# A change to a kernel

A Trainium2 kernel in raw Bass. Each change is traced through the code before it is run; then its result is given, and at the end why.

## The inputs

From the reference program:

~~~python
kernel_name = 'mk_seq_postln_d1_jaxref_r8_8279a6'
~~~

The reference program's inputs, by name, type and shape:

~~~text
L0_attn_hidden_states: float32 [8, 512, 256]
L0_attn_Wq: float32 [256, 256]
L0_attn_Wk: float32 [256, 256]
L0_attn_Wv: float32 [256, 256]
L0_attn_Wo: float32 [256, 256]
L0_attn_Wg1: float32 [8, 256]
L0_attn_Wg2: float32 [256, 8]
L0_attn_o_norm_weight: float32 [8]
L0_ffn_shared_w1: float32 [2, 256, 176]
L0_ffn_shared_b1: float32 [2, 176]
L0_ffn_shared_w2: float32 [2, 176, 256]
L0_ffn_shared_b2: float32 [2, 256]
L0_ffn_routed_w1: float32 [16, 256, 176]
L0_ffn_routed_b1: float32 [16, 176]
L0_ffn_routed_w2: float32 [16, 176, 256]
L0_ffn_routed_b2: float32 [16, 256]
L0_ffn_centroids: float32 [16, 256]
L0_ffn_bias: float32 [16]
~~~

## The kernel

This version passes the check below. Parts that the changes do not touch are left out, as marked.

~~~python
import struct
from contextlib import ExitStack
import concourse.bass as bass
from concourse import mybir
from concourse.alu_op_type import AluOpType as ALU
ACT = mybir.ActivationFunctionType
AX = mybir.AxisListType
F32 = mybir.dt.float32
F16 = mybir.dt.float16
BF16 = mybir.dt.bfloat16
I32 = mybir.dt.int32
P = 128
B, S, D = 8, 512, 256
H, HD = 32, 8
CHUNK, TOPK = 32, 4
NCH = S // CHUNK
NT = S // P
KT = D // P
CPT = P // CHUNK
KORDER = (0, 1, 3, 2)
HG = 4
NG = H // HG
SLOTS = 4
HW = 64
CR = SLOTS * HD
QW = D + D + D + HD
NE, NS, DF, KR = 16, 2, 176, 4
FS, FR = NS * DF, NE * DF
NSH = 3
CHUNKS = [(0, P), (P, P), (2 * P, FS - 2 * P)] + [(FS + P * i, P) for i in range(FR // P)]
NC = len(CHUNKS)
SCALE = HD ** -0.5
BIG = 1e30
PAD = -3e38
CHOSEN = 3e38
TOPW = NCH + 5
UNIT = 2.0 ** 15
OFF = 2.0 ** 15
ROOT = 0x5F3759DF
MOFF = {3: 0, 2: 512, 0: 896, 1: 1024}
POFF = {0: 0, 1: 512, 3: 896, 2: 1024}
SW = 1280
NU = 5
TU = NG * NU
RING = 2
PAIRS = ((0, 1, 0, 1, 0), (2, 1, 0, 2, 1), (0, 1, 2, 0, 1), (2, 0, 1, 2, 1))
BACK = ((2, 2, 2, 2, 2), (3, 3, 3, 3, 3), (3, 2, 4, 3, 3), (3, 3, 3, 3, 2))
C_FIRST, C_TOPK, C_MAX, C_BIAS = (0, 3), (3, 11), (11, 23), (23, 25)
MAX_STEPS = 2
MU = TU // MAX_STEPS
MC = (C_MAX[1] - C_MAX[0]) // MAX_STEPS
DEALT = [(c, part) for c in range(MC) for part in range(7)]
def dealt(u):
    return DEALT[u * len(DEALT) // MU:(u + 1) * len(DEALT) // MU]
C_ID, C_COS, C_SIN, C_AVG, C_BM, C_GM, C_SM, C_ONW, C_RB, C_B1 = 0, 128, 144, 160, 164, 180, 244, 308, 309, 325
C_W = C_B1 + NC
H_ID, H_IND, H_SM, H_RST = 0, 128, 192, 256
H_W = H_RST + H * CPT * (2 + 3 + 4)
G_ID, G_CQ, G_W = 0, 128, 384
ROW_G1 = 64
GRING = 4
R_SEL, R_MAX = CR, CR + NCH
UNITS2 = struct.unpack("f", struct.pack("ee", UNIT, UNIT))[0]
def gate_pieces(c):
    f0 = (c - NSH) * P
    cut = min(P, DF - f0 % DF)
    return [(0, cut, f0 // DF)] + ([(cut, P, f0 // DF + 1)] if cut < P else [])
def gates_landed(m, c):
    g = m * (NC - NSH) + c - NSH
    return sum(len(gate_pieces(NSH + n % (NC - NSH))) for n in range(g % GRING, g + 1, GRING))
GP = 2 * NE + NS
def build(nc, xT_d, x_d, wa_d, wg2_d, wo_d, w1_d, w2_d, cent_d, b2_d, cf_d, ch_d, cg_d, out_d, gates_d, rows_d):
    with ExitStack() as ctx:
        def sb(name, shape, dt=F32):
            return ctx.enter_context(nc.sbuf_tensor(name, shape, dt))
        def sem(name):
            return ctx.enter_context(nc.semaphore(name))
        W1 = sb("W1", [P, 2, KT, FS + FR], F16)
        W2 = sb("W2", [P, 2, NC, D], F16)
        WA = sb("WA", [P, KT, QW])
        WO = sb("WO", [P, KT, D])
        CENT = sb("CENT", [P, 2, KT, NE], F16)
        WG2 = sb("WG2", [P, D])
        CF = sb("CF", [P, C_W])
        CH = sb("CH", [P, H_W], F16)
        CG = sb("CG", [P, G_W], BF16)
        xT = sb("xT", [P, KT, S])
        UK = sb("UK", [P, 6144])
        UQ = sb("UQ", [P, HG * SW])
        EK = UK[:, 0:4096].bitcast(F16).rearrange("p (t h w) -> p t h w", t=NT, h=H)
        rot = UK[:, 4096:6144].rearrange("p (t c) -> p t c", t=NT)
        EQ = UQ[:, 0:4096].bitcast(F16).rearrange("p (t h w) -> p t h w", t=NT, h=H)
        PT = (UK[:, 0:HG * SW].rearrange("p (h w) -> p h w", h=HG),
              UQ[:, :].rearrange("p (h w) -> p h w", h=HG))
        ropeb = sb("ropeb", [P, 2 * D])
        KB = ropeb[:, :].rearrange("p (k d) -> p k d", k=KT)
# ... lines 97 to 100 left out
        eg = qT[:, :, :].rearrange("p k s -> p (k s)").rearrange("p (t d) -> p t d", t=NT)
        gmask = sb("gmask", [P, H, NCH])
        flag = sb("flag", [P, 3, H * NCH], F16)
        negm = flag[:, 0, 0:2 * NT * H].bitcast(F32).rearrange("p (t h) -> p t h", t=NT)
        stage_sel = (flag[:, 1:3, :], gmask[:, :, :].rearrange("p h n -> p (h n)").bitcast(F16).rearrange("p (q s) -> p q s", q=2))
# ... lines 106 to 108 left out
        rep = sb("rep", [P, H, TOPW])
        cbias = sb("cbias", [P, NT, H, NCH], F16)
        qET = sb("qET", [P, H // 2, S], F16)
        qf = qET[:, :, :].rearrange("p a s -> p (a s)").bitcast(F32)
        aT = qf[:, 0:1024].rearrange("p (k s) -> p k s", k=KT)
        kz = sb("kz", [P, H // 2, S], F16)
        CM = sb("CM", [P, H, SW // CHUNK])
        cmf = CM[:, :, :].rearrange("p h c -> p (h c)")
# ... lines 117 to 127 left out
        CENTF = er[:, 0:KT, :]
# ... lines 129 to 134 left out
        GR = sb("GR", [P, S])
# ... lines 136 to 140 left out
        hr = sb("hr", [P, 2, S])
        B2F = hr[0:GP, 0, 0:D]
        hp = sb("hp", [P, 2, 2, S], F16)
        PS = ctx.enter_context(nc.psum_tensor("PS", [P, 8, 512], F32))
        PSH = PS[:, :, :].bitcast(F16)
        BK_H, BK_Y = (4, 5), 6
        BK_PV, BK_OT = 4, 5
        ident = CF[:, C_ID:C_ID + P]
        cos = CF[:, C_COS:C_COS + 16].rearrange("p (t f) -> p t f", t=NT)
        sin = CF[:, C_SIN:C_SIN + 16].rearrange("p (t f) -> p t f", t=NT)
        avg = CF[:, C_AVG:C_AVG + CPT]
        bmask = CF[:, C_BM:C_BM + 16]
        gm_c = CF[:, C_GM:C_GM + 64].rearrange("p (t n) -> p t n", t=NT)
        sm_c = CF[:, C_SM:C_SM + 64].rearrange("p (t n) -> p t n", t=NT)
        onw = CF[:, C_ONW:C_ONW + 1]
        rbias = CF[:, C_RB:C_RB + NE]
        b1 = CF[:, C_B1:C_B1 + NC]
        identh = CH[:, H_ID:H_ID + P]
        ind = CH[:, H_IND:H_IND + 64].rearrange("p (t n) -> p t n", t=NT)
        inner = (None,) + tuple(CH[:, H_RST + o:H_RST + o + H * CPT * n] for o, n in ((0, 2), (H * CPT * 2, 3), (H * CPT * 5, 4)))
        sm_h = CH[:, H_SM:H_SM + 64].rearrange("p (t n) -> p t n", t=NT)
        identb = CG[:, G_ID:G_ID + P]
        causal_q = CG[:, G_CQ:G_CQ + 2 * P]
        s_const = sem("s_const")
        s_small = sem("s_small")
        s_w = [sem(f"s_w{n}") for n in range(4)]
        s_init = sem("s_init")
        s_one = sem("s_one")
        act_w = sem("act_w")
        dve_w = sem("dve_w")
        s_xT = sem("s_xT")
        s_x = sem("s_x")
        s_out = sem("s_out")
        pe_proj = sem("pe_proj")
        dve_rope = sem("dve_rope")
        act_v = sem("act_v")
        act_e = sem("act_e")
# ... lines 178 to 184 left out
        pe_ek = sem("pe_ek")
        act_kz = sem("act_kz")
        pe_eq = sem("pe_eq")
        act_eq = sem("act_eq")
        pe_mx = sem("pe_mx")
        dve_cm = sem("dve_cm")
        dve_sel = sem("dve_sel")
# ... lines 192 to 196 left out
        act_neg = sem("act_neg")
        s_rows = sem("s_rows")
        pe_g1 = sem("pe_g1")
        act_g1 = sem("act_g1")
# ... lines 201 to 236 left out
        def settled_wait(eng, which, count):
            if not isinstance(count, int):
                count = eng.to_reg(count)
                eng.wait_ge(s_one, 1)
            eng.wait_ge(which, count)
        block = ctx.enter_context(nc.Block())
        N_CONST, N_SMALL = 4, 5
        @block.sync
        def _(sp):
            sp.sem_inc(s_out, 16)
            sp.dma_start(xT[:, :, :], xT_d[0:1].rearrange("o (k p) s -> p (o k) s", p=P)).then_inc(s_xT, 16)
            for dst, src in ((WA[:, :, :], wa_d.rearrange("(k p) n -> p k n", p=P)),
                             (CF[:, :], cf_d), (CH[:, :], ch_d), (CG[:, :], cg_d)):
                sp.dma_start(dst, src).then_inc(s_const, 16)
            w1_v = w1_d.rearrange("(k p) n -> k p n", p=P)
            w2_v = w2_d.rearrange("(c p) n -> p c n", p=P)
            k0f = kz[:, :, :].rearrange("p a s -> p (a s)").bitcast(F32)
            sp.dma_start(UK[:, 0:FS + FR], w1_v[0]).then_inc(s_w[0], 16)
            sp.dma_start(UQ[:, 0:FS + FR], w1_v[1]).then_inc(s_w[1], 16)
            for dst, src in ((WG2[0:HD, :], wg2_d), (WG2[ROW_G1:ROW_G1 + HD, :], wg2_d), (B2F, b2_d),
                             (WO[:, :, :], wo_d.rearrange("(k p) n -> p k n", p=P)),
                             (CENTF[:, :, :], cent_d.rearrange("(k p) n -> p k n", p=P))):
                sp.dma_start(dst, src).then_inc(s_small, 16)
            sp.dma_start(qf[:, 0:13 * D].rearrange("p (c n) -> p c n", n=D), w2_v[:, 0:13]).then_inc(s_w[2], 16)
            sp.dma_start(k0f[:, 0:12 * D].rearrange("p (c n) -> p c n", n=D), w2_v[:, 13:NC]).then_inc(s_w[3], 16)
            def load_xT(b):
                sp.dma_start(xT[:, :, :], xT_d[bass.ds(b, 1)].rearrange("o (k p) s -> p (o k) s", p=P)).then_inc(s_xT, 16)
            def load_x(b):
                settled_wait(sp, pool_v, (b + 1) * NG + 1)
                sp.dma_start(x[:, :, :], x_d[bass.ds(b, 1)].rearrange("o (t p) d -> p (o t) d", p=P)).then_inc(s_x, 16)
            def store(b):
                settled_wait(sp, dve_out, (b + 1) * NT)
                sp.dma_start(out_d[bass.ds(b, 1)].rearrange("o (t p) d -> p (o t) d", p=P), x1n[:, :, :]).then_inc(s_out, 16)
            def selection_out(b):
                for n in range(2):
                    sp.wait_ge(act_sel, 2 * b + n + 1)
                    sp.dma_start(rows_d[16 * n:16 * n + 16].rearrange("(q h) n s -> (h n) q s", q=2), stage_sel[n]).then_inc(s_sel, 16)
            def bias_rows(b):
                sp.wait_ge(s_sel, 32 * (b + 1))
                sp.wait_ge(pe_mx, (b + 1) * TU + 1)
                for e in range(2):
                    r = 64 * e + R_SEL
                    sp.dma_start(qET[r:r + NCH, :, :], rows_d.rearrange("(a e) n s -> e n a s", e=2)[e]).then_inc(s_rows, 16)
                sp.wait_ge(act_neg, 2 * (b + 1))
                for e in range(2):
                    r = 64 * e + R_MAX
                    sp.dma_start(qET[r:r + 1, :, :], negT[e::2, :]).then_inc(s_rows, 16)
            def spread_gates(m):
                sp.wait_ge(act_gF, m + 1)
                sp.dma_start(gates_d[m % 2], gF[:, :]).then_inc(s_gd, 16)
                sp.wait_ge(s_gd, 16 * m + 16)
                for c in range(NSH, NC):
                    if m < B - 1 and c == C_MAX[0] + 7:
                        selection_out(m + 1)
                    g = m * (NC - NSH) + c - NSH
                    if g >= GRING:
                        sp.wait_ge(dve_h, g - GRING + 2)
                    for p0, p1, e in gate_pieces(c):
                        sp.dma_start(gB[p0:p1, g % GRING, :], gates_d[m % 2, e:e + 1, :].to_broadcast([p1 - p0, S])
                                     ).then_inc(s_gB[g % GRING], 16)
            sp.wait_ge(pe_g1, 1)
            load_xT(1)
            selection_out(0)
            bias_rows(0)
            load_x(0)
            for b in range(1, B):
                if b < B - 1:
                    sp.wait_ge(pe_g1, b + 1)
                    load_xT(b + 1)
                spread_gates(b - 1)
                bias_rows(b)
                store(b - 1)
                load_x(b)
            spread_gates(B - 1)
            store(B - 1)
            sp.wait_ge(s_out, 16 * B + 16)
        @block.tensor
        def _(pe):
            for credit in (pe_km, pe_gate, pe_mx, pe_oT):
                pe.sem_inc(credit, 1)
            pe.sem_inc(pe_y, 2)
            pe.sem_inc(pe_pv, 2)
            pe.wait_ge(s_const, 16 * N_CONST)
            def project_v(b, j):
                if j == 0:
                    pe.wait_ge(s_xT, 16 * b + 16)
                for k in range(KT):
                    pe.matmul(PS[:, BK_Y + j // 2, (j % 2) * D:(j % 2 + 1) * D], xT[:, k, j * P:(j + 1) * P],
                              WA[:, k, 2 * D:3 * D], start=(k == 0), stop=(k == KT - 1))
            def project_qk(b, j):
                for k in range(KT):
                    mm = pe.matmul(PS[:, j, :], xT[:, k, j * P:(j + 1) * P], WA[:, k, 0:2 * D],
                                   start=(k == 0), stop=(k == KT - 1))
                mm.then_inc(pe_proj, 1)
            def project(b, first, last):
                for j in range(first, last):
                    project_v(b, j)
                    project_qk(b, j)
            def rank_rows(b):
                pe.wait_ge(act_v, 2 * b + 2)
                for k in range(KT):
                    for r, t in ((0, 0), (ROW_G1, D)):
                        mm = pe.matmul(PS[r:r + HD, BK_Y, 0:D], WA[:, k, 3 * D:QW], xT[:, k, t:t + D], start=(k == 0),
                                       stop=(k == KT - 1), tile_position=(0, r))
                mm.then_inc(pe_g1, 1)
            def transpose_q(b, first, last):
                for m in range(KT):
                    for j in range(first, last):
                        mm = pe.transpose(PS[:, m, j * P:(j + 1) * P], rot[:, j, m * P:(m + 1) * P], ident)
                    if last == NT:
                        mm.then_inc(pe_qT, 1)
            def chunk_means(b, first, last):
                for j in range(first, last):
                    for m in range(KT):
                        mm = pe.matmul(PS[:, BK_Y + 1, D + m * NCH + j * CPT:D + m * NCH + (j + 1) * CPT],
                                       rot[:, j, D + m * P:D + (m + 1) * P], avg, start=True, stop=True)
                if last == NT:
                    mm.then_inc(pe_km, 1)
            def chunk_gates(b):
                pe.wait_ge(act_qT, (b + 1) * KT)
                pe.wait_ge(dve_kb, (b + 1) * KT)
                for j, bank in ((1, 3), (2, 0), (3, 1)):
                    for m in range(KT):
                        mm = pe.matmul(PS[:, bank, m * D:(m + 1) * D], qT[:, m, j * P:(j + 1) * P], KB[:, m, :],
                                       start=True, stop=True)
                    mm.then_inc(pe_gate, 1)
            def stack(E, bank, g, done):
                for j in range(NT):
                    for pr in range(2):
                        mm = pe.transpose(PSH[:, bank, pr * S + j * P:pr * S + (j + 1) * P],
                                          E[:, j, bass.ds(g * HG + 2 * pr, 2), :].rearrange("p h w -> p (h w)"), identh)
                mm.then_inc(done, 1)
            def max_unit(g, r, d):
# ... lines 370 to 372 left out
                    tiles = [(pair, 3, 0)]
                elif d < HG:
                    tiles = [(pair, 2, 0), (pair, 0, 3 * P)]
                else:
                    tiles = [(g * 2, 1, 0), (g * 2 + 1, 1, 2 * P)]
                for half in range(2):
                    if d < 2:
                        pe.matmul(PS[:, r + half, 3 * P:4 * P], identb, causal_q[:, 0:P], start=True, stop=False,
                                  skip_group_check=True)
                    elif d < HG:
                        pe.matmul(PS[:, r + half, 2 * P:4 * P], identb, causal_q, start=True, stop=False,
                                  skip_group_check=True)
                    else:
                        pe.matmul(PS[:, r + half, :].rearrange("p (a c) -> p a c", a=2)[:, :, P:2 * P], identb,
                                  causal_q.rearrange("p (a c) -> p a c", a=2), start=True, stop=False,
                                  skip_group_check=True)
                for a, t, o in tiles:
                    for half in range(2):
                        rows, w = slice(64 * half, 64 * half + 64), P * (t + 1)
                        mm = pe.matmul(PS[:, r + half, o:o + w], qET[rows, a, t * P:(t + 1) * P], kz[rows, a, 0:w],
                                       start=False, stop=True, skip_group_check=True, tile_position=(64 * half, 0))
                mm.then_inc(pe_mx, 1)
            def key_unit(g, r, d):
                r = (0, 2, BK_Y)[r]
                pair = g * 2 + d % 2
                if d < 2:
                    tiles = [(pair, 0, 0)]
                elif d < HG:
                    tiles = [(pair, 1, 0), (pair, 3, 3 * P)]
                else:
                    tiles = [(g * 2, 2, 0), (g * 2 + 1, 2, 2 * P)]
                for a, t, o in tiles:
                    for half in range(2):
                        rows, w = slice(64 * half, 64 * half + 64), S - P * t
                        mm = pe.matmul(PS[:, r + half, o:o + w], kz[rows, a, t * P:(t + 1) * P], qET[rows, a, t * P:S],
                                       start=True, stop=True, tile_position=(64 * half, 0))
                mm.then_inc(pe_sc, 1)
            def x1_transpose(m):
                pe.wait_ge(dve_ln, (m + 1) * NT)
                for k in range(KT):
                    for j in range(NT):
                        mm = pe.transpose(PS[:, 4 + k, j * P:(j + 1) * P], x1n[:, j, k * P:(k + 1) * P], ident)
                    mm.then_inc(pe_x1T, 1)
            def router(m):
                pe.wait_ge(dve_z, 2 * m + 1)
                pe.wait_ge(act_x1T, (m + 1) * KT)
                pe.wait_ge(dve_x1T, (m + 1) * KT)
                pe.wait_ge(act_g1, min(m + 2, B) if isinstance(m, int) else m + 2)
                for j in range(NT):
                    for n, (k, a, c) in enumerate((k, a, c) for k in range(KT) for a, c in ((0, 0), (0, 1), (1, 0))):
                        mm = pe.matmul(PS[:, BK_Y, j * NE:(j + 1) * NE], x1T[:, a, k, j * P:(j + 1) * P], CENT[:, c, k, :],
                                       start=(n == 0), stop=(n == 3 * KT - 1))
                mm.then_inc(pe_rt, 1)
            def gate_rows(m):
                settled_wait(pe, dve_g, m + 1)
                for j in range(NT):
                    mm = pe.transpose(PS[0:NE, BK_Y, j * P:(j + 1) * P], gat[:, j, :], ident)
                mm.then_inc(pe_gF, 1)
                for j in range(NT):
                    mm = pe.transpose(PSH[0:GP, BK_Y + 1, j * P:(j + 1) * P], gsp[:, j, :], identh)
                mm.then_inc(pe_gT, 1)
            def open_outputs(m):
                pe.wait_ge(act_gF, m + 1)
                pe.wait_ge(act_gT, m + 1)
                for j in range(NT):
                    for e in range(2):
                        pe.matmul(PS[:, BK_Y + j // 2, (j % 2) * D:(j % 2 + 1) * D], gTp[:, j * P:(j + 1) * P], B2[:, e, :],
                                  start=(j % 2 == 0 and e == 0), stop=False, skip_group_check=True)
            def hidden_cols(c):
                return CHUNKS[c] if isinstance(c, int) else (FS + (c - NSH) * P, P)
            def up(m, c, part):
                f0, w = hidden_cols(c)
                if part == 0:
                    pe.wait_ge(act_h, m * NC + c + 1)
                for n in (2 * part, 2 * part + 1):
                    k, (a, e) = n // 3, ((0, 0), (0, 1), (1, 0))[n % 3]
                    mm = pe.matmul(PS[0:w, BK_H[c % 2], :], W1[:, a, k, bass.ds(f0, w)], x1T[:, e, k, :],
                                   start=(n == 0), stop=(n == 5))
                if part == 2:
                    mm.then_inc(pe_h, 1)
            def down(m, c, slot, j):
                w = hidden_cols(c)[1]
                if j == 0:
                    pe.wait_ge(pool_hp, m * NC + c + 3)
                for a, e in ((0, 0), (0, 1), (1, 0)):
                    last = isinstance(c, int) and c == NC - 1 and (a, e) == (1, 0)
                    mm = pe.matmul(PS[:, BK_Y + j // 2, (j % 2) * D:(j % 2 + 1) * D], hp[0:w, slot, a, j * P:(j + 1) * P],
                                   W2[0:w, e, bass.ds(c, 1), :].rearrange("p o n -> p (o n)"), start=False, stop=last,
                                   skip_group_check=True)
                if j == NT - 1:
                    mm.then_inc(pe_y, 1)
            def turn(b, m, more):
# ... lines 465 to 495 left out
                for i in range(NG // 2):
                    for u in range(2):
# ... lines 498 to 502 left out
                        if u == 0:
                            pe.wait_ge(pool_e, (b + 1) * NT + 1)
                        pe.wait_ge(act_kz, n + 1)
                        stack(EK, 2, i * 2 + u, pe_ek)
                        pe.wait_ge(act_eq, n + 1)
                        stack(EQ, 3, i * 2 + u, pe_eq)
                        if m is not None:
                            for j in range(NT):
# ... lines 511 to 524 left out
                for i in range(MAX_STEPS):
                    for u in range(MU):
                        if u == 1 and i == 0:
                            pe.wait_ge(act_kz, (b + 1) * NG + 1)
                            pe.wait_ge(act_eq, (b + 1) * NG + 1)
                        pe.wait_ge(dve_cm, b * TU + i * MU + u + 1)
                        max_unit(i * (NG // MAX_STEPS) + u // NU, u % RING, u % NU)
                        for cc, part in dealt(u):
                            c = i * MC + C_MAX[0] + cc
                            if i == 0 and part == 0 and cc in (2, 3):
                                pe.wait_ge(act_sel, 2 * b + cc - 1)
                            if m is not None and part < 3:
                                up(m, c, part)
                            elif m is not None:
                                down(m, c - 1, (C_MAX[0] + cc - 1) % 2, part - 3)
                            if i == 0 and part == 2 and cc in (1, 2):
                                selection_rows(c, cc - 1)
                if m is not None:
# ... lines 543 to 546 left out
                    for j in range(NT):
                        down(m, NC - 3, (NC - 3) % 2, j)
                pe.wait_ge(dve_cm, (b + 1) * TU + RING)
                for j in (0, 2, 1, 3):
                    r = ROW_G1 * (j // 2)
                    mm = pe.matmul(PS[:, j // 2, (j % 2) * D:(j % 2 + 1) * D], g1T[r:r + HD, (j % 2) * P:(j % 2 + 1) * P],
                                   WG2[r:r + HD, :], start=True, stop=True, tile_position=(r, 0))
                    if j % 2:
                        mm.then_inc(pe_g, 1)
                for j in range(NT):
                    pe.wait_ge(dve_bias, b * NT + j + 1)
                    mm = pe.transpose(PS[0:H, 2 + j // 3, j * P:(j + 1) * P], negm[:, j, :], ident)
                    if j >= 2:
                        mm.then_inc(pe_neg, 1)
                def late_down(c):
                    for j in range(NT):
                        down(m, c, c % 2, j)
                if m is not None:
                    late_down(NC - 2)
                    late_down(NC - 1)
                pe.wait_ge(s_rows, 64 * (b + 1))
                pe.wait_ge(act_eg, 2 * b + 2)
                def unit(g, gs, d):
                    pe.wait_ge(act_p, b * TU + g * NU + d + 1 + RING - BACK[gs][d])
                    if gs == 1 and d == 0 and m is not None:
                        pe.wait_ge(dve_z, 2 * m + 3)
                    key_unit(g, PAIRS[gs][d], d)
                def outputs(g, gs, n):
                    t = KORDER[n]
                    pe.wait_ge(pool_p, (b * NG + g) * NT + n + 1)
                    if n == 0:
                        pe.wait_ge(pool_v, b * NG + g + 1 + 1)
                        pe.wait_ge(dve_o, b * NG + g + 1)
                    o, w = POFF[t], S - P * t
                    for hh in range(HG):
                        mm = pe.matmul(PS[32 * hh:32 * hh + HD + 1, BK_PV, t * P:S], vst[:, gs % 2, t, hh, :], PT[gs % 2][:, hh, o:o + w],
                                       start=(n == 0), stop=(n == NT - 1), skip_group_check=True, tile_position=(0, 32 * hh))
                    if n == NT - 1:
                        mm.then_inc(pe_pv, 1)
                def to_tokens(g):
                    n = b * NG + g
                    pe.wait_ge(dve_o, n + 1 + 1)
                    pe.wait_ge(dve_otok, n + 1)
                    for j in range(NT):
                        mm = pe.transpose(PS[:, BK_OT, j * P:(j + 1) * P], osb[:, j * P:(j + 1) * P], ident)
                    mm.then_inc(pe_oT, 1)
                def group(g, gs):
                    for d in range(3):
                        unit(g, gs, d)
                    if gs > 1:
                        to_tokens(g - 2)
                    for t in range(NT):
                        outputs(g - 1, gs - 1, t)
                        if t + 3 < NU:
                            unit(g, gs, t + 3)
                for d in range(NU):
                    unit(0, 0, d)
                group(1, 1)
                for i in range(NG // 2 - 1):
                    for u in range(2):
                        group(i * 2 + 2 + u, 2 + u)
                if more:
                    pe.wait_ge(act_p, (b + 1) * TU + RING - 1)
                    project_v(b + 1, 0)
                to_tokens(NG - 2)
                for t in range(NT):
                    outputs(NG - 1, NG - 1, t)
                if more:
                    pe.wait_ge(act_p, (b + 1) * TU + RING)
                    project_qk(b + 1, 0)
                to_tokens(NG - 1)
                if more:
                    project(b + 1, 1, NT - 1)
                pe.wait_ge(dve_on, (b + 1) * (NG // 2))
# ... lines 621 to 653 left out
        def _(act):
            for credit in (act_kz, act_eq):
                act.sem_inc(credit, 1)
            act.sem_inc(act_h, 2)
# ... lines 658 to 662 left out
            def high_w2(n):
                c0, c1 = ((0, 13), (13, NC))[n]
                act.wait_ge(s_w[n + 2], 16)
                src = qf if n == 0 else kz[:, :, :].rearrange("p a s -> p (a s)").bitcast(F32)
                nc.scalar.activation(W2[:, 0, c0:c1, :].rearrange("p c n -> p (c n)"), src[:, 0:(c1 - c0) * D],
                                     ACT.Copy).then_inc(act_w, 1)
            def relu(m, c, slot):
                w = CHUNKS[c][1] if isinstance(c, int) else P
                act.wait_ge(pe_h, m * NC + c + 1)
                act.wait_ge(pool_hp, m * NC + c + 1)
                bias = b1[0:w, c:c + 1] if isinstance(c, int) else b1[:, bass.ds(c, 1)]
                nc.scalar.activation(hr[0:w, slot, :], PS[0:w, BK_H[c % 2], :], ACT.Relu, bias=bias).then_inc(act_h, 1)
            def high(m, c, slot):
                w = CHUNKS[c][1] if isinstance(c, int) else P
                if isinstance(c, int) and c < NSH:
                    act.wait_ge(act_h, m * NC + c + 3)
                else:
                    act.wait_ge(dve_h, m * (NC - NSH) + c - NSH + 2)
                act.wait_ge(pe_y, m * NC + c + 1)
                nc.scalar.activation(hp[0:w, slot, 0, :], hr[0:w, slot, :], ACT.Copy).then_inc(s_high, 1)
            def chunks(m, first, last):
                for c in range(first, last):
                    relu(m, c, c % 2)
                    high(m, c, c % 2)
            def x1T_parts(m):
                for k in range(KT):
                    act.wait_ge(pe_x1T, m * KT + k + 1)
                    if k == 0:
                        act.wait_ge(pe_y, m * NC + 2)
                    nc.scalar.activation(x1T[:, 0, k, :], PS[:, 4 + k, :], ACT.Copy).then_inc(act_x1T, 1)
            def route(m):
                act.wait_ge(pe_rt, m + 1)
                nc.scalar.activation(er[:, :, :].rearrange("p t e -> p (t e)"), PS[:, BK_Y, 0:NT * NE], ACT.Exp,
                                     scale=-1.0).then_inc(act_rt, 1)
            def gate_rows(m):
                act.wait_ge(pe_gF, m + 1)
                if m > 0:
                    act.wait_ge(s_gd, 16 * m)
                nc.scalar.activation(gF[:, :], PS[0:NE, BK_Y, :], ACT.Copy).then_inc(act_gF, 1)
                act.wait_ge(pe_gT, m + 1)
                nc.scalar.activation(gTp, PSH[0:GP, BK_Y + 1, 0:S], ACT.Copy).then_inc(act_gT, 1)
            def stack_high(b, first, last):
                for j in range(first, last):
                    act.wait_ge(dve_rope, b * NT + j + 1)
                    if j == 0:
                        act.wait_ge(pe_pv, b * NG + 2)
                    for E, c0, s0, step in ((EQ, 0, 0, 1), (EK, D, 0, 2)):
                        src = rot[:, j, c0:c0 + D].rearrange("p (h d) -> p h d", h=H).unsqueeze(2).to_broadcast([P, H, 2, HD])
                        dst = E[:, j, :, 0:CR].rearrange("p h (s d) -> p h s d", s=SLOTS)[:, :, s0:s0 + step + 1:step, :]
                        nc.scalar.activation(dst, src, ACT.Copy).then_inc(act_e, 1)
            def copy_v(b):
                for i in range(2):
                    act.wait_ge(pe_proj, b * NT + 2 * i + 2)
                    if i == 0:
                        act.wait_ge(dve_x1, 2 * b + 1)
                    nc.scalar.activation(v[:, 2 * i:2 * i + 2, :].rearrange("p t d -> p (t d)"), PS[:, BK_Y + i, :],
                                         ACT.Copy).then_inc(act_v, 1)
            def turn(b, m, more):
# ... lines 721 to 736 left out
                for i in range(0, NG // 2):
                    for u in range(2):
# ... lines 739 to 743 left out
                        nc.scalar.activation(kz[:, bass.ds(i * 4 + u * 2, 2), :],
                                             PSH[:, 2, :].rearrange("p (a s) -> p a s", a=2), ACT.Copy).then_inc(act_kz, 1)
                        act.wait_ge(pe_eq, n + 1)
                        nc.scalar.activation(qET[:, bass.ds(i * 4 + u * 2, 2), :],
                                             PSH[:, 3, :].rearrange("p (a s) -> p a s", a=2), ACT.Copy).then_inc(act_eq, 1)
                        if m is not None:
                            high(m, c, (C_TOPK[0] + u) % 2)
# ... lines 751 to 761 left out
                def output_gate(i):
                    act.wait_ge(pe_g, 2 * b + i + 1)
                    nc.scalar.activation(eg[:, 2 * i:2 * i + 2, :].rearrange("p t d -> p (t d)"), PS[:, i, :], ACT.Tanh,
                                         scale=0.5).then_inc(act_eg, 1)
                def maxima(n):
                    act.wait_ge(pe_neg, 2 * b + n + 1)
                    s0, s1 = ((0, 3 * P), (3 * P, S))[n]
                    nc.scalar.activation(negT[:, s0:s1], PS[0:H, 2 + n, s0:s1], ACT.Copy, scale=1.0 / UNIT).then_inc(act_neg, 1)
                if m is not None:
                    relu(m, NC - 2, NC % 2)
# ... lines 772 to 779 left out
                def probabilities(g, gs):
                    for d in range(NU):
                        act.wait_ge(pe_sc, b * TU + g * NU + d + 1)
                        if d == 0:
                            act.wait_ge(pe_pv, b * NG + g + 1)
# ... lines 785 to 822 left out
            for c in range(NSH, NC):
                relu(m, c, c % 2)
        @block.gpsimd
        def _(pool):
            for credit in (pool_v, pool_e):
                pool.sem_inc(credit, 1)
            pool.sem_inc(pool_hp, 2)
            zero = pool.to_reg(0.0)
            nc.gpsimd.memset(hp[:, :, :, :], 0.0).then_inc(s_one, 1)
            nc.gpsimd.memset(vst[:, :, :, :, HD:HD + 1], 1.0).then_inc(s_init, 1)
            pool.drain()
            pool.wait_ge(dve_w, 2)
            def low(m, c, slot):
                w = CHUNKS[c][1] if isinstance(c, int) else P
                pool.wait_ge(s_high, m * NC + c + 1)
                nc.gpsimd.tensor_tensor(hp[0:w, slot, 1, :], hr[0:w, slot, :], hp[0:w, slot, 0, :],
                                        ALU.subtract).then_inc(pool_hp, 1)
            def turn(b, m):
                settled_wait(pool, pe_pv, b * NG + 2)
                nc.gpsimd.memset(EQ[:, :, :, CR:HW].bitcast(F32), 0.0)
                nc.gpsimd.memset(EK[:, :, :, R_MAX:HW].bitcast(F32), UNITS2)
                for j in range(NT):
                    nc.gpsimd.tensor_scalar(EK[:, j, :, CR:CR + NCH], ind[:, j:j + 1, :].to_broadcast([P, H, NCH]),
                                            1.0, 0.0, ALU.mult, ALU.add)
                    for n, (E, c0, hi, lo, step) in enumerate(((EQ, 0, 0, 2, 1), (EK, D, 0, 1, 2))):
                        pool.wait_ge(act_e, (b * NT + j) * 2 + n + 1)
                        src = rot[:, j, c0:c0 + D].rearrange("p (h d) -> p h d", h=H).unsqueeze(2).to_broadcast([P, H, 2, HD])
                        e4 = E[:, j, :, 0:CR].rearrange("p h (s d) -> p h s d", s=SLOTS)
                        ins = nc.gpsimd.tensor_tensor(e4[:, :, lo:lo + step + 1:step, :], src,
                                                      e4[:, :, hi:hi + step + 1:step, :], ALU.subtract)
                    ins.then_inc(pool_e, 1)
                if m is not None:
                    for c in range(*C_FIRST):
                        low(m, c, c % 2)
                    for (first, last), steps in ((C_TOPK, NG // 2), (C_MAX, MAX_STEPS)):
                        n = (last - first) // steps
                        pool.drain()
                        for i in range(0, steps):
                            for u in range(n):
                                low(m, i * n + first + u, (first + u) % 2)
                    for c in range(*C_BIAS):
                        low(m, c, c % 2)
                def stage(g, gs):
                    settled_wait(pool, pe_pv, b * NG + g + 1)
                    vg = v[:, :, bass.ds(g * HG * HD, HG * HD)].rearrange("p t (h d) -> p t h d", h=HG)
                    ones = vst[:, gs % 2, :, :, HD:HD + 1].to_broadcast([P, NT, HG, HD])
                    nc.gpsimd.tensor_tensor(vst[:, gs % 2, :, :, 0:HD], vg, ones, ALU.mult).then_inc(pool_v, 1)
                def causal(g, gs):
                    for n, t in enumerate(KORDER):
                        if n != 2:
                            settled_wait(pool, act_p, b * TU + g * NU + (2, HG, HG, NU)[n] + RING)
                        block = PT[gs % 2][:, :, POFF[t]:POFF[t] + P]
                        nc.gpsimd.affine_select(block, block, [[0, HG], [1, P]], ALU.is_ge, zero, base=0,
                                                channel_multiplier=-1).then_inc(pool_p, 1)
                settled_wait(pool, act_v, (b + 1) * 2)
                stage(0, 0)
                for i in range(0, NG // 2 - 1):
                    for u in range(2):
                        causal(i * 2 + u, u)
                        stage(i * 2 + u + 1, u + 1)
                causal(NG - 2, 0)
                stage(NG - 1, 1)
                causal(NG - 1, 1)
# ... lines 886 to 892 left out
        def _(dve):
# ... lines 894 to 900 left out
            nc.vector.memset(sc[:, :, NE:TOPW], PAD)
            nc.vector.tensor_tensor(rep[:, :, 0:NCH], gm_c[:, 0:1, :].to_broadcast([P, H, NCH]),
                                    sm_c[:, 0:1, :].to_broadcast([P, H, NCH]), ALU.max)
            dve.drain()
            nc.vector.tensor_scalar(cbias[:, 0], rep[:, :, 0:NCH], -OFF, None, ALU.max).then_inc(s_init, 1)
            def low_w2(n):
                c0, c1 = ((0, 13), (13, NC))[n]
                dve.wait_ge(act_w, n + 3)
                src = qf if n == 0 else kz[:, :, :].rearrange("p a s -> p (a s)").bitcast(F32)
                nc.vector.tensor_tensor(W2[:, 1, c0:c1, :].rearrange("p c n -> p (c n)"), src[:, 0:(c1 - c0) * D],
                                        W2[:, 0, c0:c1, :].rearrange("p c n -> p (c n)"), ALU.subtract).then_inc(dve_w, 1)
            def link(ins):
                dve.drain()
                return ins
            def gated(m, c, slot, split=False):
                r = (m * (NC - NSH) + c - NSH) % GRING
                dve.wait_ge(s_gB[r], 16 * gates_landed(m, c))
                dve.wait_ge(act_h, m * NC + c + 3)
                nc.vector.tensor_tensor(hr[:, slot, :], hr[:, slot, :], gB[:, r, :], ALU.mult).then_inc(dve_h, 1)
                if split:
                    dve.drain()
                    dve.wait_ge(pe_y, m * NC + c + 1)
                    nc.vector.tensor_copy(hp[:, slot, 0, :], hr[:, slot, :]).then_inc(s_high, 1)
            def root_guess(n):
                a, y, t = ms[:, 0:n], ry[:, 0:n], rt[:, 0:n]
                link(nc.vector.tensor_scalar(t.bitcast(I32), a.bitcast(I32), 1, None, ALU.logical_shift_right))
                link(nc.vector.tensor_scalar(y.bitcast(I32), t.bitcast(I32), -1.0, float(ROOT), ALU.mult, ALU.add))
            def newton(n, steps):
                a, y, t = ms[:, 0:n], ry[:, 0:n], rt[:, 0:n]
                for _ in range(steps):
                    link(nc.vector.tensor_tensor(t, y, y, ALU.mult))
                    link(nc.vector.scalar_tensor_tensor(out=t, in0=t, scalar=-0.5, in1=a, op0=ALU.mult, op1=ALU.mult))
                    link(nc.vector.scalar_tensor_tensor(out=y, in0=t, scalar=1.5, in1=y, op0=ALU.add, op1=ALU.mult))
            def layernorm(src, dst, done):
# ... lines 935 to 943 left out
                for j in range(NT):
                    nc.vector.tensor_scalar(dst[:, j, :], src[:, j, :], mv[:, j, 0:1], ry[:, j:j + 1],
                                            ALU.subtract, ALU.mult).then_inc(done, 1)
            def x1T_parts(m):
                for k in range(KT):
                    dve.wait_ge(act_x1T, m * KT + k + 1)
                    nc.vector.tensor_tensor(x1T[:, 1, k, :], PS[:, 4 + k, :], x1T[:, 0, k, :], ALU.subtract).then_inc(dve_x1T, 1)
# ... lines 951 to 972 left out
            def finish(m):
                dve.wait_ge(pe_y, (m + 1) * NC + 2)
                for i in range(2):
                    xs = x1n[:, 2 * i:2 * i + 2, :].rearrange("p t d -> p (t d)")
                    nc.vector.scalar_tensor_tensor(out=xs, in0=xs, scalar=2.0, in1=PS[:, BK_Y + i, :],
                                                   op0=ALU.mult, op1=ALU.add).then_inc(dve_z, 1)
                dve.drain()
                layernorm(x1n, x1n, dve_out)
                dve.drain()
            def rope(b, first, last):
                for j in range(first, last):
# ... lines 984 to 991 left out
                    nc.vector.tensor_tensor(o[:, :, 0, :], o[:, :, 0, :], w[:, :, 1, :], ALU.subtract)
                    nc.vector.tensor_tensor(o[:, :, 1, :], o[:, :, 1, :], w[:, :, 0, :], ALU.add).then_inc(dve_rope, 1)
                    dve.drain()
            def block_diagonal(b):
                dve.wait_ge(pe_km, b + 1 + 1)
                for k in range(KT):
                    nc.vector.tensor_tensor(
                        KB[:, k, :].rearrange("p (h n) -> p h n", n=NCH),
                        PS[:, BK_Y + 1, D + k * NCH:D + (k + 1) * NCH].unsqueeze(1).to_broadcast([P, 16, NCH]),
                        bmask.unsqueeze(2).to_broadcast([P, 16, NCH]), ALU.mult).then_inc(dve_kb, 1)
            def best(b, j, bank, part):
                w = CPT * (j + 1)
                if part == 0:
                    dve.wait_ge(pe_gate, b * 3 + j + 1)
                    nc.vector.tensor_tensor(gmask[:, :, 0:w], PS[:, bank, :].rearrange("p (h n) -> p h n", n=NCH)[:, :, 0:w],
                                            gm_c[:, j:j + 1, 0:w].to_broadcast([P, H, w]), ALU.add).then_inc(dve_gm, 1)
                    dve.drain()
                for h in range(part * H // 2, (part + 1) * H // 2):
                    nc.vector.max(top8[:, h, :], gmask[:, h, 0:w])
# ... lines 1011 to 1033 left out
            def turn(b, m, more):
# ... lines 1035 to 1040 left out
                else:
# ... lines 1042 to 1046 left out
                    nc.vector.tensor_tensor(B2[:, 1, :], B2F, B2[:, 0, :], ALU.subtract).then_inc(dve_w, 1)
                    nc.vector.tensor_scalar(WO[:, :, :], WO[:, :, :], onw, None, ALU.mult).then_inc(dve_w, 1)
                waiting = iter(range(*C_TOPK) if m is not None else ())
                def gate_next():
                    for c in waiting:
                        gated(m, c, c % 2)
                        break
# ... lines 1054 to 1067 left out
                for i in range(0, MAX_STEPS):
                    for u in range(MU):
                        dve.wait_ge(pe_mx, b * TU + i * MU + u + 1 + 1)
                        h0, d = (i * (NG // MAX_STEPS) + u // NU) * HG, u % NU
                        src = PS[:, 2 * (u % RING):2 * (u % RING) + 2, :].rearrange("p e (c k) -> p e c k", k=CHUNK)
# ... lines 1073 to 1092 left out
                def copy_outputs(g):
                    dve.wait_ge(pe_pv, b * NG + g + 1 + 2)
                    nc.vector.tensor_copy(osb[:, :], PS[:, BK_PV, :]).then_inc(dve_o, 1)
                def keep(g, u):
                    dve.wait_ge(pe_oT, b * NG + g + 1 + 1)
                    nc.vector.tensor_copy(otok[:, :, u * HG:(u + 1) * HG, :],
                                          PS[:, BK_OT, :].rearrange("p (t h d) -> p t h d", t=NT, h=HG)[:, :, :, 0:HD + 1]
                                          ).then_inc(dve_otok, 1)
                def two_groups(i, last):
# ... lines 1102 to 1123 left out
                    link(nc.vector.scalar_tensor_tensor(out=eg_4, in0=eg_4, scalar=1.0, in1=sq,
                                                        op0=ALU.add, op1=ALU.mult).then_inc(dve_on, 1))
                copy_outputs(0)
                dve.wait_ge(act_eg, b * 2 + 2)
# ... lines 1128 to 1135 left out
                for i in range(2):
                    dve.wait_ge(pe_att, 2 * b + i + 1)
                    nc.vector.tensor_tensor(x1n[:, 2 * i:2 * i + 2, :].rearrange("p t d -> p (t d)"), PS[:, 4 + i, :],
                                            x[:, 2 * i:2 * i + 2, :].rearrange("p t d -> p (t d)"), ALU.add).then_inc(dve_x1, 1)
                dve.drain()
                layernorm(x1n, x1n, dve_ln)
# ... lines 1142 to 1155 left out
def kernel(**inputs):
    import numpy as np
    import ml_dtypes
    import concourse.bacc as bacc
    from concourse.bass_utils import run_bass_kernel_spmd as run
    a = {k[3:]: np.asarray(val) for k, val in inputs.items()}
    f32 = np.float32
    x = np.ascontiguousarray(a["attn_hidden_states"])
    cf = np.zeros((P, C_W), f32)
    p = np.arange(P)
    cf[:, C_ID:C_ID + P] = np.eye(P, dtype=f32)
    inv_freq = f32(1.0) / np.power(f32(10000.0), np.arange(0, HD, 2, dtype=f32) / f32(HD))
    freqs = np.arange(S, dtype=f32)[:, None] * inv_freq[None, :].astype(f32)
    tab = lambda t: t.astype(f32).reshape(NT, P, HD // 2).transpose(1, 0, 2).reshape(P, -1)
    cf[:, C_COS:C_COS + 16] = tab(np.cos(freqs))
    cf[:, C_SIN:C_SIN + 16] = tab(np.sin(freqs))
    cf[:, C_AVG:C_AVG + CPT] = (p[:, None] // CHUNK == np.arange(CPT)) / f32(CHUNK)
    cf[:, C_BM:C_BM + 16] = p[:, None] // HD == np.arange(16)
    own = (np.arange(NT)[None, :, None] * CPT + p[:, None, None] // CHUNK)
    n = np.arange(NCH)[None, None, :]
    cf[:, C_GM:C_GM + 64] = np.where(n < own, 0.0, -BIG).reshape(P, -1)
    cf[:, C_SM:C_SM + 64] = np.where(n == own, 0.0, -OFF).reshape(P, -1)
    ch = np.zeros((P, H_W), np.float16)
    ch[:, H_ID:H_ID + P] = np.eye(P)
    ch[:, H_IND:H_IND + 64] = np.where(n == own, UNIT, 0.0).reshape(P, -1)
    ch[:, H_RST:] = np.concatenate([np.tile(np.arange(w) != 0, H) for w in (2 * CPT, 3 * CPT, 4 * CPT)])
    ch[:, H_SM:H_SM + 64] = np.where(n == own, 0.0, -OFF).reshape(P, -1)
    cg = np.zeros((P, G_W), f32)
    cg[:, G_ID:G_ID + P] = np.eye(P)
    cg[:, G_CQ:G_CQ + 2 * P] = np.tile(np.where(p[None, :] > p[:, None], -BIG, 0.0), 2)
    cf[:, C_ONW] = np.tile(a["attn_o_norm_weight"], P // HD)
    cf[:, C_RB:C_RB + NE] = a["ffn_bias"][None, :]
    b1 = np.concatenate([a["ffn_shared_b1"].reshape(-1), a["ffn_routed_b1"].reshape(-1)])
    w2f = np.concatenate([a["ffn_shared_w2"].reshape(-1, D), a["ffn_routed_w2"].reshape(-1, D)])
    w2 = np.zeros((NC * P, D), f32)
    for c, (f0, m) in enumerate(CHUNKS):
        cf[0:m, C_B1 + c] = b1[f0:f0 + m]
        w2[c * P:c * P + m] = w2f[f0:f0 + m]
    cols = lambda w: w.transpose(1, 0, 2).reshape(D, -1)
    arrays = {
        "in_xT": x.transpose(0, 2, 1),
        "in_x": x,
        "in_wa": np.concatenate([a["attn_Wq"].T, a["attn_Wk"].T, a["attn_Wv"].T, a["attn_Wg1"].T], axis=1),
        "in_wg2": a["attn_Wg2"].T,
        "in_wo": a["attn_Wo"].T,
        "in_w1": np.concatenate([cols(a["ffn_shared_w1"]), cols(a["ffn_routed_w1"])], axis=1),
        "in_w2": w2,
        "in_cent": a["ffn_centroids"].T,
        "in_b2": np.concatenate([a["ffn_routed_b2"], a["ffn_routed_b2"], a["ffn_shared_b2"]]),
        "in_cf": cf,
        "in_ch": ch,
        "in_cg": cg.astype(ml_dtypes.bfloat16),
    }
    arrays = {key: np.ascontiguousarray(val) for key, val in arrays.items()}
    nc = bacc.Bacc("TRN2", target_bir_lowering=False, num_devices=1)
    args = [nc.dram_tensor(key, val.shape, mybir.dt.from_np(val.dtype), kind="ExternalInput").ap()
            for key, val in arrays.items()]
    args.append(nc.dram_tensor("out", (B, S, D), F32, kind="ExternalOutput").ap())
    args.append(nc.dram_tensor("gates", (2, NE, S), F32, kind="Internal").ap())
    args.append(nc.dram_tensor("rows", (H, NCH, S), F16, kind="Internal").ap())
    build(nc, *args)
    return run(nc, [arrays], core_ids=[0]).results[0]["out"]
~~~

## The check

Each version is built for the chip and then run in the instruction-level simulator with its race detector on. The run must end, and the outputs must be finite and agree with the reference within bounds. A version can fail by a data race, a semaphore race, a deadlock, NaN or inf, wrong values, a read of memory that it has not written, or a refusal by the build. The simulator fills memory that was never written with NaN and refuses most reads of bytes that still belong to an earlier tile. The race detector takes semaphore waits and drains, with what follows from them, as order. Queue order serves between TensorE's matmuls and transposes, except in the row-tile case below; on another engine it does not order a compute instruction's write after an earlier compute instruction's read, whatever the distance. It also counts as data races, when nothing orders them, two engines on one PSUM bank and 32-partition quadrant, reads included; two matmuls from different row tiles of one tiling mode into one bank and quadrant; and two Pool instructions in which different Q7 cores both read or both write the same 16 partitions, the cores being counted from each operand's start partition. A wait on an engine's compute instruction covers its earlier compute instructions. Most reads of SBUF or PSUM bytes last written under another tensor's name are refused, padding included.

## Change 1, to the kernel above

~~~diff
--- before.py
+++ after.py
@@ -1,4 +1,3 @@
-import struct
 from contextlib import ExitStack
 import concourse.bass as bass
 from concourse import mybir
@@ -60,7 +59,6 @@
 ROW_G1 = 64
 GRING = 4
 R_SEL, R_MAX = CR, CR + NCH
-UNITS2 = struct.unpack("f", struct.pack("ee", UNIT, UNIT))[0]
 def gate_pieces(c):
     f0 = (c - NSH) * P
     cut = min(P, DF - f0 % DF)
@@ -69,7 +67,7 @@
     g = m * (NC - NSH) + c - NSH
     return sum(len(gate_pieces(NSH + n % (NC - NSH))) for n in range(g % GRING, g + 1, GRING))
 GP = 2 * NE + NS
-def build(nc, xT_d, x_d, wa_d, wg2_d, wo_d, w1_d, w2_d, cent_d, b2_d, cf_d, ch_d, cg_d, out_d, gates_d, rows_d):
+def build(nc, xT_d, x_d, wa_d, wg2_d, wo_d, w1_d, w2_d, cent_d, b2_d, cf_d, ch_d, cg_d, kr_d, out_d, gates_d, rows_d):
     with ExitStack() as ctx:
         def sb(name, shape, dt=F32):
             return ctx.enter_context(nc.sbuf_tensor(name, shape, dt))
@@ -156,7 +154,6 @@
         rbias = CF[:, C_RB:C_RB + NE]
         b1 = CF[:, C_B1:C_B1 + NC]
         identh = CH[:, H_ID:H_ID + P]
-        ind = CH[:, H_IND:H_IND + 64].rearrange("p (t n) -> p t n", t=NT)
         inner = (None,) + tuple(CH[:, H_RST + o:H_RST + o + H * CPT * n] for o, n in ((0, 2), (H * CPT * 2, 3), (H * CPT * 5, 4)))
         sm_h = CH[:, H_SM:H_SM + 64].rearrange("p (t n) -> p t n", t=NT)
         identb = CG[:, G_ID:G_ID + P]
@@ -271,12 +268,17 @@
                 for n in range(2):
                     sp.wait_ge(act_sel, 2 * b + n + 1)
                     sp.dma_start(rows_d[16 * n:16 * n + 16].rearrange("(q h) n s -> (h n) q s", q=2), stage_sel[n]).then_inc(s_sel, 16)
-            def bias_rows(b):
+            def selection_in(b):
+                sp.wait_ge(act_kz, (b + 1) * NG + 1)
+                for e in range(2):
+                    r = 64 * e + R_SEL
+                    sp.dma_start(kz[r:r + NCH + 1, :, :], kr_d).then_inc(s_rows, 16)
+                sp.wait_ge(act_eq, (b + 1) * NG + 1)
                 sp.wait_ge(s_sel, 32 * (b + 1))
-                sp.wait_ge(pe_mx, (b + 1) * TU + 1)
                 for e in range(2):
                     r = 64 * e + R_SEL
                     sp.dma_start(qET[r:r + NCH, :, :], rows_d.rearrange("(a e) n s -> e n a s", e=2)[e]).then_inc(s_rows, 16)
+            def maximum_in(b):
                 sp.wait_ge(act_neg, 2 * (b + 1))
                 for e in range(2):
                     r = 64 * e + R_MAX
@@ -288,6 +290,8 @@
                 for c in range(NSH, NC):
                     if m < B - 1 and c == C_MAX[0] + 7:
                         selection_out(m + 1)
+                    if m < B - 1 and c == C_MAX[0] + 9:
+                        selection_in(m + 1)
                     g = m * (NC - NSH) + c - NSH
                     if g >= GRING:
                         sp.wait_ge(dve_h, g - GRING + 2)
@@ -297,14 +301,15 @@
             sp.wait_ge(pe_g1, 1)
             load_xT(1)
             selection_out(0)
-            bias_rows(0)
+            selection_in(0)
+            maximum_in(0)
             load_x(0)
             for b in range(1, B):
                 if b < B - 1:
                     sp.wait_ge(pe_g1, b + 1)
                     load_xT(b + 1)
                 spread_gates(b - 1)
-                bias_rows(b)
+                maximum_in(b)
                 store(b - 1)
                 load_x(b)
             spread_gates(B - 1)
@@ -388,7 +393,7 @@
                                   skip_group_check=True)
                 for a, t, o in tiles:
                     for half in range(2):
-                        rows, w = slice(64 * half, 64 * half + 64), P * (t + 1)
+                        rows, w = slice(64 * half, 64 * half + R_SEL), P * (t + 1)
                         mm = pe.matmul(PS[:, r + half, o:o + w], qET[rows, a, t * P:(t + 1) * P], kz[rows, a, 0:w],
                                        start=False, stop=True, skip_group_check=True, tile_position=(64 * half, 0))
                 mm.then_inc(pe_mx, 1)
@@ -403,7 +408,7 @@
                     tiles = [(g * 2, 2, 0), (g * 2 + 1, 2, 2 * P)]
                 for a, t, o in tiles:
                     for half in range(2):
-                        rows, w = slice(64 * half, 64 * half + 64), S - P * t
+                        rows, w = slice(64 * half, 64 * half + R_MAX + 1), S - P * t
                         mm = pe.matmul(PS[:, r + half, o:o + w], kz[rows, a, t * P:(t + 1) * P], qET[rows, a, t * P:S],
                                        start=True, stop=True, tile_position=(64 * half, 0))
                 mm.then_inc(pe_sc, 1)
@@ -563,8 +568,7 @@
                         down(m, c, c % 2, j)
                 if m is not None:
                     late_down(NC - 2)
-                    late_down(NC - 1)
-                pe.wait_ge(s_rows, 64 * (b + 1))
+                pe.wait_ge(s_rows, 96 * (b + 1))
                 pe.wait_ge(act_eg, 2 * b + 2)
                 def unit(g, gs, d):
                     pe.wait_ge(act_p, b * TU + g * NU + d + 1 + RING - BACK[gs][d])
@@ -599,7 +603,11 @@
                         outputs(g - 1, gs - 1, t)
                         if t + 3 < NU:
                             unit(g, gs, t + 3)
-                for d in range(NU):
+                for d in range(2):
+                    unit(0, 0, d)
+                if m is not None:
+                    late_down(NC - 1)
+                for d in range(2, NU):
                     unit(0, 0, d)
                 group(1, 1)
                 for i in range(NG // 2 - 1):
@@ -839,11 +847,10 @@
                                         ALU.subtract).then_inc(pool_hp, 1)
             def turn(b, m):
                 settled_wait(pool, pe_pv, b * NG + 2)
-                nc.gpsimd.memset(EQ[:, :, :, CR:HW].bitcast(F32), 0.0)
-                nc.gpsimd.memset(EK[:, :, :, R_MAX:HW].bitcast(F32), UNITS2)
-                for j in range(NT):
-                    nc.gpsimd.tensor_scalar(EK[:, j, :, CR:CR + NCH], ind[:, j:j + 1, :].to_broadcast([P, H, NCH]),
-                                            1.0, 0.0, ALU.mult, ALU.add)
+                if b == 0:
+                    nc.gpsimd.memset(EQ[:, :, :, CR:HW].bitcast(F32), 0.0)
+                    nc.gpsimd.memset(EK[:, :, :, CR:HW].bitcast(F32), 0.0)
+                for j in range(NT):
                     for n, (E, c0, hi, lo, step) in enumerate(((EQ, 0, 0, 2, 1), (EK, D, 0, 1, 2))):
                         pool.wait_ge(act_e, (b * NT + j) * 2 + n + 1)
                         src = rot[:, j, c0:c0 + D].rearrange("p (h d) -> p h d", h=H).unsqueeze(2).to_broadcast([P, H, 2, HD])
@@ -1205,6 +1212,8 @@
         "in_cf": cf,
         "in_ch": ch,
         "in_cg": cg.astype(ml_dtypes.bfloat16),
+        "in_kr": np.broadcast_to(np.concatenate([np.where(np.arange(S)[None, :] // CHUNK == np.arange(NCH)[:, None], UNIT, 0.0),
+                                                 np.full((1, S), UNIT)])[:, None, :], (NCH + 1, H // 2, S)).astype(np.float16),
     }
     arrays = {key: np.ascontiguousarray(val) for key, val in arrays.items()}
     nc = bacc.Bacc("TRN2", target_bir_lowering=False, num_devices=1)
~~~

### Trace

**Step 1. The diff, hunk by hunk.**
- `struct` and `UNITS2` go.
- `build` gains `kr_d` after `cg_d`.
- The view `ind` goes.
- `bias_rows` splits. `selection_in` adds two DMAs of `kr_d` into `kz` rows 32..48 and 96..112, then the two selection DMAs into `qET` rows 32..47 and 96..111. `maximum_in` fills `qET` rows 48 and 112. The `pe_mx` wait is gone; `act_kz` and `act_eq` waits are new.
- `spread_gates(m)` calls `selection_in(m + 1)` at c = 20.
- `max_unit` contracts 32 rows per half, `key_unit` 49.
- PE waits `s_rows` for `96 * (b + 1)`. `late_down(NC - 1)` moves after units 0 and 1.
- Pool clears the padding of EQ and EK only at `b == 0` and no longer writes indicator columns.
- The host adds `in_kr`.

**Step 2. Shapes, names and argument order.** R_SEL = CR = 32 and R_MAX = 48. The host joins (16,512) and (1,512), inserts an axis and broadcasts to (17,16,512) in fp16. The destination `kz[r:r+17, :, :]` has that shape and dtype. `in_kr` follows `in_cg` in the dictionary, as `kr_d` follows `cg_d`. UNIT = 32768 fits fp16. Both sides lead with partitions and run contiguously, and the starts 32 and 96 are legal for DMA. No printed use of `ind` or `UNITS2` remains. Shapes agree.

**Step 3. Is the score algebra unchanged?** Old `kz` rows 32+n held UNIT where token s has s//32 == n. `np.arange(S)[None, :] // CHUNK == np.arange(NCH)[:, None]` gives the same. Old row 48 held UNIT, and so does the 17th row. Old rows 49..63 met zeros in `qET`, so dropping them alters nothing. The maxima formerly had zeros in `qET` rows 32..63, so contracting rows 0..31 gives the same sum.

**Step 4. Stale padding at b ≥ 1.** EK and EQ share bytes with PT. After turn 0, columns 32..63 of E hold halves of fp32 probabilities, and low halves may form fp16 NaN patterns. Do these reach a result? `stack` transposes E: column w of a head becomes row w or 64+w, and a bad column can spoil only its own output row. Rows 32..48 of `kz` are overwritten by `kr_d`. Rows 32..47 of `qET` are overwritten by the rows DMA, and row 48 by `negT`. `key_unit` stops at `64 * half + R_MAX + 1`, exclusive of row 49, and `max_unit` stops at 32. Rows 49..63 and 113..127 are therefore never contracted. The Pool subtraction touches columns below CR only. `aT`, a view of `qET`, is a separate later use. Garbage travels through PSUM and a Copy but reaches no printed arithmetic that feeds an output.

**Step 5. Unwritten memory at b = 0.** W1 staging fills 3168 of 4096 floats, so the rest starts as NaN. The two memsets at `b == 0` cover `CR:HW` in both tensors, and ACT and Pool write columns 0..31. PE waits `pool_e >= (b + 1) * NT + 1` = 5, one credit and four increments, which covers the earlier memsets. Later turns read bytes already written under the same tensor names.

**Step 6. Do the DMA writes race with PE reads?** For b = 0, `selection_in` waits `act_kz >= 9`, a credit plus eight group copies, before writing `kz`. It waits `act_eq >= 9` before `qET`. Max units may still be running, which is what the removed `pe_mx` wait guarded. They now read rows 0..31 and 64..95 only, while the DMAs write from 32 and 96, so the partitions are disjoint. Row 48 is likewise outside the max read. Key units start after `s_rows`. Each turn issues 2 + 2 + 2 DMAs of 16, that is 96: turn 0 gives 96, turn 3 gives 384, turn 7 gives 768. An increment of the next turn needs `act_kz` of that turn, hence PE already past the previous `s_rows` wait. PE waits for the full total, which is what the Trainium skill (DMA: Bandwidth & Descriptors) requires before data counts as landed.

**Step 7. DRAM `rows_d`.** The read waits `s_sel >= 32 * (b + 1)`, both stores complete. The following turn's stores wait for `act_sel` of that turn, which lies behind PE's passage of `s_rows`. Reads and writes are ordered both ways.

**Step 8. Can SP block on the new call?** In `spread_gates(m)`, c = 20 comes after `selection_out(m + 1)` at c = 18. The kz and qET copies precede the max phase. Selection rows are issued at chunks 12 and 13, whose gate rows SP has already sent. The `s_sel` wait needs only DMAs issued two chunks earlier. Nothing printed there needs chunk 20's gate row. No cycle.

**Step 9. Moved `late_down(NC - 1)`.** NC = 25. Units 0 and 1 wait for `act_p >= b * 20 + 1` and `b * 20 + 2`; with RING = 2 credits both hold once turn b−1's probabilities are done. Unit 2 needs a new `act_p`, and it follows the down. Chunk 24's high waits `pe_y >= m * 25 + 25`, which two credits and downs 0..22 give. Its low half is in Pool's `C_BIAS`, before `stage`. The waits now ahead of the down are `s_rows` and `act_eg`: they need `act_neg` and `pe_g`, whose PE work precedes this point, and SP's last gate row needs `dve_h` from earlier chunks. Parts of `turn` on ACT and DVE are left out, so their interleaving is not guessed at.

**Step 10. PSUM banks.** Units 0 and 1 use banks 0..3 (PAIRS[0] = 0, 1). The down accumulates in banks 6 and 7. The first key unit on bank 6 is group 1, d = 0, which waits `dve_z >= 2 * m + 3`. So accumulation and the reads of banks 6 and 7 in `finish` are complete first.

**Step 11. Row tiles.** K = 32 puts max units in the 32-row mode, the mode of the K = 8 rank matmuls. Is there a collision across row tiles? Max halves write bank r from row tile 0 and bank r+1 from row tile 64. The rank matmuls put row 0 in bank 0 and row 64 in bank 1: the same assignment. The K = 49 units occupy the 64-row tiles at 0 and 64 as before, on separate banks. The Trainium skill (PSUM) warns of different row tiles in one bank; this pairing keeps them apart.

**Step 12. Pool after the removed memsets.** The wait `pe_pv >= b * NG + 2` remains. At b = 1 it is 10, all eight groups done, and PE waited `pool_p` for each. Pool's subtraction therefore follows the affine selects and PT reads. E and `rot` reads are still guarded by `act_e`.

**Step 13. Weighing.** No certain fault emerged. The riskiest new access is the stale padding turned into possible NaN rows of `kz` and `qET`. It is closed by the slice ending at `R_MAX + 1` together with the 17-row and 16+1-row DMAs. Residual risk lies in how intermediate NaN patterns are treated and in the omitted turn order. The forecast is that the version passes.

Verdict before the run: it passes the check (chance of passing: 75 in 100).

### Result

The version produced NaN or inf.

~~~text
NonfiniteError: PS has 406 nan elements, 0.30975341796875%
~~~

## Trying a fix

406 NaN at 0.30975341796875% means 131072 elements, which is [128, 1024]: one fp16 bank view, as read by the ACT copies of `PSH[:, 2, :]` and `PSH[:, 3, :]`. The refused access is likely such a copy; the message does not name its bank or turn. EK and EQ share bytes with PT. From b = 1 on, columns `CR:HW` still hold halves of the last turn's fp32 probabilities, and some halves are fp16 NaN patterns. `stack` transposes all 64 columns of each head, so they reach PSUM before any DMA overwrites rows of `kz` or `qET`. The line `if b == 0:` set this off. While the ACT copies read all 128 rows, both paddings must hold finite values before `stack` in every turn. The Pool memsets do that before `pool_e`; later row DMAs or narrower contractions come too late.

~~~diff
--- before.py
+++ after.py
@@ -848,7 +848,6 @@
             def turn(b, m):
                 settled_wait(pool, pe_pv, b * NG + 2)
-                if b == 0:
-                    nc.gpsimd.memset(EQ[:, :, :, CR:HW].bitcast(F32), 0.0)
-                    nc.gpsimd.memset(EK[:, :, :, CR:HW].bitcast(F32), 0.0)
+                nc.gpsimd.memset(EQ[:, :, :, CR:HW].bitcast(F32), 0.0)
+                nc.gpsimd.memset(EK[:, :, :, CR:HW].bitcast(F32), 0.0)
                 for j in range(NT):
                     for n, (E, c0, hi, lo, step) in enumerate(((EQ, 0, 0, 2, 1), (EK, D, 0, 1, 2))):
~~~

Every turn now zeroes columns 32..63 of both tensors after the `pe_pv` wait, and `pool_e` tells PE that this is done. ACT writes only columns 0..31, so the writes stay disjoint. No semaphore count changes, and the indicators still arrive from `kr_d`. The memsets follow the order that the earlier kernel used. What remains is a fault the NaN hid: the moved `late_down(NC - 1)`, the 32-row max tiles or the new DMA order beside left-out lines. Chance of passing: 86 in 100.

The patched version passed the check.

The run confirms that clearing both paddings each turn removes the NaN and that no further fault shows; it does not identify the instruction. "one fp16 bank view" is not the only fit: two whole fp32 banks, as DVE reads for the maxima, also hold 131072 elements. By the printed code the patch quiets the check and leaves the scores the same. It gives up the memsets saved after turn 0. The patched version was not run on a chip.

## Why change 1 failed

The deciding rule is the check's own: NaN met on the way is a failure, even where no output depends on it. Before the change, the two memsets and the indicator writes replaced all of columns 32..63 in every turn, ahead of `pool_e`.

The DVE read of the maxima can be set aside: the matmuls behind it contract rows 0..31 of each half, none of the stale padding.

On a chip this looks harmless, by the printed code: `kr_d`, the rows DMA and `negT` replace rows 32..48 of each half, and the matmuls stop at `R_SEL` or `R_MAX + 1`. The memsets remove the NaN, but for the scores they only satisfy the checker. Chip outputs: not run.

The trace in hindsight. Step 4 went wrong. It saw that low halves "may form fp16 NaN patterns", then closed with "Garbage travels through PSUM and a Copy but reaches no printed arithmetic that feeds an output".

That answers whether results are spoiled. It did not test the finding against a check that also fails on NaN met on the way, and Step 13 only listed "how intermediate NaN patterns are treated" as a residual risk. Thousands of leftover low halves, about one in 32 of them a NaN pattern if spread evenly, make a NaN all but certain by turn 1.

Step 13 repeated the error by offering the slice ending at `R_MAX + 1` as the closing line, although it acts only after the copies.

Step 5 is right for b = 0, but "already written under the same tensor names" excludes only unwritten memory, not NaN bit patterns. The points on DMA counts and partition bounds in Steps 6 and 2 are consistent with the patched version, which keeps all those lines.

Step 9 gives the waits of units 0 and 1 a wrong factor: `TU = NG * NU` is 40, so they are `act_p >= b * 40 + 1` and `b * 40 + 2`; 20 is `MU`. Its point that the two credits satisfy both waits once the last turn's probabilities are done still holds, and the slip plays no part in the failure.

To carry over. When a per-turn clear of padding becomes a first-turn clear, list what else writes those bytes, including through views of another dtype, and check every later transpose or copy of the padding for NaN patterns. Showing that no matmul contracts the padding does not satisfy a check that flags NaN on the way.
